# A change to a kernel

A Trainium2 kernel in Tile for eight cores. Each change is traced through the code before it is run; then its result is given, and at the end why.

## The inputs

From the reference program:

~~~python
kernel_name = 'mk_seq_preln_d1_jaxref_r4_dba53b'
~~~

The reference program's inputs, by name, type and shape, before any split over the cores:

~~~text
L0_attn_hidden_states: bfloat16 [8, 1024, 256]
L0_attn_cos: bfloat16 [256, 16]
L0_attn_sin: bfloat16 [256, 16]
L0_attn_wq: bfloat16 [256, 256]
L0_attn_bq: bfloat16 [256]
L0_attn_wk: bfloat16 [256, 256]
L0_attn_wv: bfloat16 [256, 256]
L0_attn_bv: bfloat16 [256]
L0_attn_wo: bfloat16 [256, 256]
L0_attn_bo: bfloat16 [256]
L0_ffn_gate_w: bfloat16 [16, 256]
L0_ffn_Wg: bfloat16 [16, 512, 256]
L0_ffn_Wu: bfloat16 [16, 512, 256]
L0_ffn_Wd: bfloat16 [16, 256, 512]
L0_ffn_Ws_g: bfloat16 [512, 256]
L0_ffn_Ws_u: bfloat16 [512, 256]
L0_ffn_Ws_d: bfloat16 [256, 512]
~~~

## The kernel

This version passes the check below. Parts that the changes do not touch are left out, as marked.

~~~python
from concourse import mybir
import concourse.bass as bass
from concourse.replica_groups import get_cc_xor_peer_info
BF = mybir.dt.bfloat16
F32 = mybir.dt.float32
I32 = mybir.dt.int32
AF = mybir.ActivationFunctionType
OP = mybir.AluOpType
AX = mybir.AxisListType
PSUM = bass.MemoryType.PSUM
ALL = [list(range(8))]
EPS = 1e-5
NT = 8
NE = 16
ENGS = (mybir.EngineType.PE, mybir.EngineType.Activation, mybir.EngineType.DVE, mybir.EngineType.Pool, mybir.EngineType.SP)
CAP = 128
ND = 6
NF = 6
SAFE = 60.0
SEARCH = 5
def input_shard_spec():
    return {"L0_attn_hidden_states": (("core_a", "core_b", "hbm"), None, None)}
def kernel(tc, ins, outs):
    nc = tc.nc
    x_in = ins["L0_attn_hidden_states"]
    wtp_ = tc.tile_pool(name="wtp", bufs=1)
    wtp = wtp_.__enter__()
    const = tc.tile_pool(name="const", bufs=1)
    cp = const.__enter__()
    dram_ = tc.tile_pool(name="dram", bufs=1, space=bass.MemoryType.DRAM)
    dram = dram_.__enter__()
    atc_ = tc.tile_pool(name="atc", bufs=1)
    ac = atc_.__enter__()
    nc.scalar.preload_act_table_set("natural_log_exp_and_others")
    x_sb = ac.tile([128, NT, 256], BF, name="x_sb")
    xr = x_in[0].rearrange("(t p) d -> p t d", p=128)
    wraw = {nm: ac.tile([128, 2, 256], BF, name=f"{nm}_sb") for nm in ("wv", "wo")}
    uS = cp.tile([128, 4, 512], BF, name="uS")
    for i, nm in enumerate(("wk", "wq")):
        wraw[nm] = uS[:, i, :].rearrange("p (k n) -> p k n", k=2)
    def load_w(eng, nm):
        eng.dma_start(wraw[nm][:], ins["L0_attn_" + nm][:, :].rearrange("(k p) n -> p k n", p=128))
    brow = ac.tile([1, 256], BF, name="brow")
    cs_sb = ac.tile([128, 2, 2, 16], BF, name="cs_sb")
    bv_bc = ac.tile([128, 256], BF, name="bv_bc")
    bo_row = ac.tile([1, 256], BF, name="bo_row")
    gw_sb = ac.tile([16, 256], BF, name="gw_sb")
# ... lines 48 to 59 left out
    bo_col = ac.tile([128, 2], BF, name="bo_col")
    nc.sync.dma_start(bo_col[:], ins["L0_attn_bo"][:].rearrange("(k p) -> p k", p=128))
    bo_bc = ac.tile([128, 2, 128], BF, name="bo_bc")
    nc.sync.dma_start(gw_sb[:], ins["L0_ffn_gate_w"][:, :])
    idf = cp.tile([128, 128], F32, name="idf")
# ... lines 65 to 67 left out
    idb = cp.tile([128, 128], BF, name="idb")
    nc.gpsimd.tensor_copy(idb[:], idf[:])
    epsb = cp.tile([128, 1], F32, name="epsb")
    nc.vector.memset(epsb[:], EPS)
    one1 = ac.tile([1, 1], BF, name="one1")
    nc.vector.memset(one1[:], 1.0)
    gS = cp.tile([128, 4, 512], BF, name="gS")
    nc.vector.memset(gS[:, 0, :], 0.0)
    wpad = {}
    for nm in ("wk", "wq"):
        wpad[nm] = ac.tile([128, 2, 16, 32], BF, name=f"{nm}_pad")
        nc.vector.memset(wpad[nm][:], 0.0)
    bpad = ac.tile([1, 20, 32], BF, name="bpad")
    nc.gpsimd.memset(bpad[:], 0.0)
    nc.gpsimd.memset(bpad[:, 16:20, 16:17], 1.0)
    vA = ac.tile([128, NT, 16, 32], BF, name="vA")
    nc.gpsimd.memset(vA[:, :, :, 16:32], 0.0)
    nc.gpsimd.memset(vA[:, :, :, 16:17], 1.0)
    csp = ac.tile([128, 2, 2, 4, 32], BF, name="csp")
    rot = ac.tile([128, 4, 32], BF, name="rot")
    blk4 = ac.tile([128, 4], BF, name="blk4")
# ... lines 89 to 105 left out
    wTg = wtp.tile([128, 2, 17, 512], BF, name="wTg", offset=0)
    wTu = wtp.tile([128, 2, 17, 512], BF, name="wTu", offset=2 * 17 * 1024)
    wTd = wtp.tile([128, 4, 17, 256], BF, name="wTd", offset=4 * 17 * 1024)
    x1 = cp.tile([128, NT, 256], F32, name="x1")
    h2x = cp.tile([128, NT, 288], BF, name="h2x")
    hd = dram.tile([1024, 288], BF, name="hd")
    acc = [dram.tile([1024, 256], F32, name=f"acc{a}") for a in range(2)]
    se = cp.tile([128, 1024], F32, name="se")
    rmh = cp.tile([128, 2], F32, name="rmh")
    h2T = cp.tile([128, 2, 1024], BF, name="h2T")
    gwT = cp.tile([128, 2, 16], BF, name="gwT")
    st = cp.tile([128, NT, 16], F32, name="stk")
    def load_weights(names, e0, n):
        wg, wu, wd = names
        for dst, src in ((wTg, wg), (wTu, wu)):
            for k in range(2):
                nc.sync.dma_start(dst[:, k, e0:e0 + n, :].rearrange("p e f -> p (e f)"), src[:, k * 128:(k + 1) * 128], transpose=True)
        for k in range(4):
            nc.sync.dma_start(wTd[:, k, e0:e0 + n, :].rearrange("p e f -> p (e f)"), wd[:, k * 128:(k + 1) * 128], transpose=True)
    def layernorm(pool, src, t0, n, tag, rstd=True):
        st_ = pool.tile([128, n, 6], F32, name=f"st_{tag}", tag=f"st{n}")
        mv = pool.tile([128, n, 2], F32, name=f"mv_{tag}", tag=f"mv{n}")
        for i in range(n):
            nc.vector.bn_stats(st_[:, i, :], src[:, t0 + i, :])
        for i in range(n):
            nc.vector.bn_aggr(mv[:, i, :], st_[:, i, :])
        rs = pool.tile([128, n], F32, name=f"rs_{tag}", tag=f"rs{n}")
        if rstd:
            ln_rstd(mv, rs)
        return mv, rs
    def ln_rstd(mv, rs):
        nc.scalar.activation(rs[:], mv[:, :, 1], AF.Ln, bias=epsb[:])
        nc.scalar.activation(rs[:], rs[:], AF.Exp, scale=-0.5)
    tri = cp.tile([128, 128], BF, name="tri")
    onesb = cp.tile([128, 128], BF, name="onesb")
    slotc = cp.tile([128, 1], F32, name="slotc")
    grp = cp.tile([128, 8, 16], BF, name="grp")
    nslotc = cp.tile([128, 1], F32, name="nslotc")
    jp = cp.tile([128, 2], F32, name="jp")
    nc.gpsimd.memset(onesb[:], 1.0)
    def routing_consts():
# ... lines 147 to 149 left out
        sl_i = ac.tile([128, 1], I32, name="sl_i")
# ... lines 151 to 153 left out
        grp1 = ac.tile([128, 16], F32, name="grp1")
        nc.vector.tensor_reduce(grp1[:], idf[:].rearrange("p (j e) -> p e j", e=16), AX.X, OP.add)
        nc.gpsimd.tensor_copy(grp[:], grp1[:].unsqueeze(1).broadcast_to([128, 8, 16]))
        jw_i = ac.tile([128, 8, 16], I32, name="jw_i")
        nc.gpsimd.iota(jw_i[:], pattern=[[1, 8], [0, 16]], base=1, channel_multiplier=0)
        jw = ac.tile([128, 128], F32, name="jw")
# ... lines 160 to 163 left out
    with tc.tile_pool(name="att", bufs=1) as ap_, tc.tile_pool(name="pp", bufs=4) as ppool, \
            tc.tile_pool(name="wk", bufs=2) as wk, tc.tile_pool(name="wk1", bufs=1) as wk1, \
            tc.tile_pool(name="sc", bufs=2, space=PSUM) as scp, \
            tc.tile_pool(name="avp", bufs=1, space=PSUM) as avp, \
            tc.tile_pool(name="misc", bufs=1, space=PSUM) as mp:
        def misc(dt=F32):
            return mp.tile([128, 512 if dt == F32 else 1024], dt, name="m_f" if dt == F32 else "m_b", tag="m")
        xn = ap_.tile([128, NT, 256], BF, name="xn")
        xT = ap_.tile([128, 2, 1024], BF, name="xT")
        qT = [ap_.tile([128, 1024], BF, name=f"qT{g}") for g in range(4)]
        kT = [ap_.tile([128, 1024], BF, name=f"kT{g}") for g in range(4)]
        bcol = ap_.tile([128, 2, 4], F32, name="bcol")
        csT = ap_.tile([128, 2, 256], BF, name="csT")
        nmax = ap_.tile([128, 2, 4, 4], F32, name="nmax")
        flag = ap_.tile([1, 1], I32, name="flag")
        att = xn
        def ln1(hf, ln):
            mv, rs = ln
            for i in range(4):
                t = hf * 4 + i
                (nc.gpsimd if i == 3 else nc.vector).tensor_scalar(xn[:, t, :], x_sb[:, t, :], mv[:, i, 0:1], rs[:, i:i + 1],
                                        op0=OP.subtract, op1=OP.mult)
        def ln1_tr(hf, first=False):
            tp = misc(BF)
            for k in range(2):
                for i in range(4):
                    nc.tensor.transpose(tp[:, k * 512 + i * 128:k * 512 + (i + 1) * 128], xn[:, hf * 4 + i, k * 128:(k + 1) * 128], idb[:])
            if first:
                for k in range(2):
                    nc.scalar.copy(xT[:, k, hf * 512:(hf + 1) * 512], tp[:, k * 512:(k + 1) * 512])
            else:
                nc.vector.tensor_copy(xT[:, :, hf * 512:(hf + 1) * 512], tp[:].rearrange("p (k n) -> p k n", k=2))
        def proj_mm(ps, nm, g, hf):
            for k in range(2):
                nc.tensor.matmul(ps, lhsT=wpad[nm][:, k, 4 * g:4 * g + 4, :].rearrange("p h d -> p (h d)"),
                                 rhs=xT[:, k, hf * 512:(hf + 1) * 512], start=(k == 0), stop=(k == 1))
        def proj(g, a, hf):
            dst, nm = ((qT[g], "wq"), (kT[g], "wk"))[a]
            ps = misc()
            proj_mm(ps[:], nm, g, hf)
            nc.vector.tensor_scalar(dst[:, hf * 512:(hf + 1) * 512], ps[:], bcol[:, a, g:g + 1], None, op0=OP.add)
        def cs_tr():
            mb = misc(BF)
            for a in range(2):
                for t in range(2):
                    nc.tensor.transpose(mb[:, a * 256 + t * 128:a * 256 + t * 128 + 128],
                                        csp[:, a, t].rearrange("p h d -> p (h d)"), idb[:])
            nc.vector.tensor_copy(csT[:].rearrange("p a n -> p (a n)"), mb[:, 0:512])
        def rope(g, a):
            dst = (qT, kT)[a][g]
            ps = misc()
            nc.tensor.matmul(ps[:, 0:256], lhsT=rot[:].rearrange("p h d -> p (h d)"), rhs=dst[:, 768:1024], start=True, stop=True)
            t1 = wk1.tile([128, 256], BF, name="t1", tag="t1")
            t2 = wk1.tile([128, 256], BF, name="t2", tag="t2")
            nc.vector.tensor_tensor(t2[:], ps[:, 0:256], csT[:, 1, :], op=OP.mult)
            nc.vector.tensor_tensor(t1[:], dst[:, 768:1024], csT[:, 0, :], op=OP.mult)
            nc.vector.tensor_tensor(dst[:, 768:1024], t1[:], t2[:], op=OP.add)
        def vproj(t0):
            ps = misc()
            for i in range(2):
                for k in range(2):
                    nc.tensor.matmul(ps[:, i * 256:(i + 1) * 256], lhsT=xT[:, k, (t0 + i) * 128:(t0 + i + 1) * 128], rhs=wraw["wv"][:, k, :],
                                     start=(k == 0), stop=(k == 1))
            nc.vector.tensor_tensor(vA[:, t0:t0 + 2, :, 0:16], ps[:].rearrange("p (t h d) -> p t h d", t=2, d=16),
                                    bv_bc[:].rearrange("p (h d) -> p h d", d=16).unsqueeze(1).broadcast_to([128, 2, 16, 16]), op=OP.add)
        sgw = ap_.tile([128, 16], F32, name="sgw")
        xg = ap_.tile([128, NT, 16], F32, name="xg")
        wog = ap_.tile([128, 2, 3, 16], BF, name="wog")
        tmp = {}
        def gate_prep():
            mb = misc(BF)
            for k in range(2):
                nc.tensor.transpose(mb[:, k * 16:k * 16 + 16], gw_sb[:, k * 128:(k + 1) * 128], idb[0:16, 0:16])
            nc.vector.tensor_copy(gwT[:].rearrange("p k e -> p (k e)"), mb[:, 0:32])
        def wo_tr():
            mb = misc(BF)
            for c in range(2):
                for k in range(2):
                    nc.tensor.transpose(mb[:, k * 256 + c * 128:k * 256 + (c + 1) * 128], wraw["wo"][:, c, k * 128:(k + 1) * 128], idb[:])
            woT = tmp["woT"] = wk.tile([128, 2, 256], BF, name="woT", tag="osb")
            nc.vector.tensor_copy(woT[:].rearrange("p k n -> p (k n)"), mb[:, 0:512])
        def wo_gate():
            ps = misc()
            for c in range(2):
                for k in range(2):
                    nc.tensor.matmul(ps[:, c * 16:(c + 1) * 16], lhsT=tmp["woT"][:, k, c * 128:(c + 1) * 128], rhs=gwT[:, k, :],
                                     start=(k == 0), stop=(k == 1))
            for k in range(2):
                nc.tensor.matmul(ps[:, 32:48], lhsT=onesb[:], rhs=gwT[:, k, :], start=(k == 0), stop=(k == 1))
            nc.vector.tensor_copy(sgw[:], ps[:, 32:48])
            r = wk.tile([128, 2, 16], F32, name="wr", tag="wr")
# ... lines 255 to 259 left out
        def x_tr(hf):
            mb = misc(BF)
            for k in range(2):
                for i in range(4):
                    nc.tensor.transpose(mb[:, k * 512 + i * 128:k * 512 + (i + 1) * 128], x_sb[:, hf * 4 + i, k * 128:(k + 1) * 128], idb[:])
            xr_ = tmp["x", hf] = wk.tile([128, 2, 512], BF, name="xr_", tag="sq")
            nc.vector.tensor_copy(xr_[:].rearrange("p k n -> p (k n)"), mb[:])
        def x_gate(hf):
            ps = misc()
            for i in range(4):
                n = 0
                for l in (tmp["x", hf][:, :, i * 128:(i + 1) * 128], bo_bc[:]):
                    for k in range(2):
                        nc.tensor.matmul(ps[:, i * 16:(i + 1) * 16], lhsT=l[:, k, :], rhs=gwT[:, k, :], start=(n == 0), stop=(n == 3))
                        n += 1
            nc.vector.tensor_copy(xg[:, hf * 4:hf * 4 + 4, :].rearrange("p t e -> p (t e)"), ps[:, 0:64])
        sqs = {}
        def square(g, a):
            sq = wk.tile([128, 1024], BF, name="sq", tag="sq")
            src = (qT, kT)[a][g]
            nc.gpsimd.tensor_tensor(sq[:], src[:], src[:], op=OP.mult)
            sqs[(g, a)] = sq
        def norms(g, a):
            sq = sqs.pop((g, a))
            ps = misc()
            for t in range(8):
                nc.tensor.matmul(ps[:, t * 4:t * 4 + 4], lhsT=sq[:, t * 128:(t + 1) * 128], rhs=blk4[:], start=True, stop=True)
            nc.vector.tensor_reduce(nmax[:, a, g, :], ps[:, 0:32].rearrange("p (t h) -> p h t", h=4), AX.X, OP.max)
        fl = {}
        def set_flag_a():
            ps = misc()
            for a in range(2):
                nc.tensor.transpose(ps[0:16, a * 128:(a + 1) * 128], nmax[:, a].rearrange("p g h -> p (g h)"), idf[:])
            n2 = wk1.tile([16, 2], F32, name="n2", tag="n2")
            nc.vector.tensor_reduce(n2[:], ps[0:16, 0:256].rearrange("p (a n) -> p a n", a=2), AX.X, OP.max)
            pr = wk1.tile([16, 1], F32, name="pr", tag="pr")
            nc.vector.tensor_tensor(pr[:], n2[:, 0:1], n2[:, 1:2], op=OP.mult)
            un = wk1.tile([16, 1], BF, name="un", tag="un")
            nc.vector.tensor_scalar(un[:], pr[:], (4.0 * SAFE) ** 2, None, op0=OP.is_le)
            fl["un"] = un
        def set_flag_b():
            ps2 = misc()
            nc.tensor.matmul(ps2[0:1, 0:1], lhsT=fl["un"][:], rhs=one16[:], start=True, stop=True)
            nc.vector.tensor_copy(flag[:], ps2[0:1, 0:1])
        one16 = ap_.tile([16, 1], BF, name="one16")
        nc.gpsimd.memset(one16[:], 1.0)
        one128 = ap_.tile([1, 128], BF, name="one128")
        nc.gpsimd.memset(one128[:], 1.0)
        def soft(qh, lgp, mv, rs):
            t0 = qh * 4
            u = wk.tile([128, 4, 16], F32, name="u", tag="u")
            nc.vector.tensor_tensor(u[:], lgp, xg[:, t0:t0 + 4, :], op=OP.add)
            ms = wk.tile([128, 4, 16], F32, name="ms", tag="ms")
            nc.vector.tensor_tensor(ms[:], mv[:, :, 0:1].broadcast_to([128, 4, 16]), sgw[:].unsqueeze(1).broadcast_to([128, 4, 16]), op=OP.mult)
            nc.vector.tensor_tensor(u[:], u[:], ms[:], op=OP.subtract)
            nc.vector.tensor_tensor(u[:], u[:], rs[:].unsqueeze(2).broadcast_to([128, 4, 16]), op=OP.mult)
            mx = wk.tile([128, 4, 1], F32, name="mx", tag="mx")
            nc.vector.tensor_reduce(mx[:, :, 0], u[:], AX.X, OP.max)
            nc.vector.tensor_tensor(u[:], u[:], mx[:].broadcast_to([128, 4, 16]), op=OP.subtract)
            nc.scalar.activation(u[:], u[:], AF.Exp)
            sm = wk.tile([128, 4, 1], F32, name="sm", tag="sm")
            nc.vector.tensor_reduce(sm[:, :, 0], u[:], AX.X, OP.add)
            nc.vector.reciprocal(sm[:], sm[:])
            nc.vector.tensor_tensor(st[:, t0:t0 + 4, :], u[:], sm[:].broadcast_to([128, 4, 16]), op=OP.mult)
        def score_cols(qh):
            sth = st[:, qh * 4:qh * 4 + 4, :]
            hi = h2x[:, qh * 4:qh * 4 + 4, 256:272]
            nc.gpsimd.tensor_copy(hi, sth)
            nc.gpsimd.tensor_tensor(h2x[:, qh * 4:qh * 4 + 4, 272:288], sth, hi, op=OP.subtract)
        def se_half(qh, ps, eng):
            st8 = wk.tile([128, 4, 8, 16], F32, name="st8", tag="sq")
            nc.vector.tensor_copy(st8[:], st[:, qh * 4:qh * 4 + 4, :].unsqueeze(2).broadcast_to([128, 4, 8, 16]))
            for i in range(4):
                nc.tensor.transpose(ps[:, i * 128:(i + 1) * 128], st8[:, i].rearrange("p j e -> p (j e)"), idf[:])
            eng(se[:, qh * 512:(qh + 1) * 512], ps)
            nc.vector.tensor_reduce(rmh[:, qh:qh + 1], se[:, qh * 512:(qh + 1) * 512], AX.X, OP.max)
        def route_mm(lgp, aT):
            for i in range(4):
                n = 0
                for k in range(2):
                    for j in range(3):
                        nc.tensor.matmul(lgp[:, i, :], lhsT=aT[:, k, i * 128:(i + 1) * 128], rhs=wog[:, k, j, :], start=(n == 0), stop=(n == 5))
                        n += 1
        def store_h2(qh):
            nc.sync.dma_start(hd[qh * 512:(qh + 1) * 512, :].rearrange("(t p) d -> p t d", p=128), h2x[:, qh * 4:qh * 4 + 4, :])
        def post0():
            tl = {}
            def a_tr():
                aT = tl["aT"] = wk1.tile([128, 2, 512], BF, name="aT", tag="aT")
                mb = misc(BF)
                for i in range(4):
                    for k in range(2):
                        nc.tensor.transpose(mb[:, k * 512 + i * 128:k * 512 + i * 128 + 128], att[:, i, k * 128:(k + 1) * 128], idb[:])
                nc.vector.tensor_copy(aT[:].rearrange("p k n -> p (k n)"), mb[:])
            def wo(i2):
                ps = misc()
                for i in range(2):
                    tt = i2 * 2 + i
                    o = ps[:, i * 256:(i + 1) * 256]
                    for k in range(2):
                        nc.tensor.matmul(o, lhsT=tl["aT"][:, k, tt * 128:(tt + 1) * 128], rhs=wraw["wo"][:, k, :], start=(k == 0), stop=False)
                    nc.tensor.matmul(o, lhsT=one128[:], rhs=bo_row[:], start=False, stop=True)
                t0 = i2 * 2
                nc.vector.tensor_tensor(x1[:, t0:t0 + 2, :].rearrange("p t d -> p (t d)"), ps[:],
                                        x_sb[:, t0:t0 + 2, :].rearrange("p t d -> p (t d)"), op=OP.add)
            def ln2():
                tl["ln"] = layernorm(wk, x1, 0, 4, "b0")
            def norm():
                mv, rs = tl["ln"]
                for i in range(4):
                    nc.vector.tensor_scalar(h2x[:, i, 0:256], x1[:, i, :], mv[:, i, 0:1], rs[:, i:i + 1], op0=OP.subtract, op1=OP.mult)
            def route():
                ps = misc()
                lgp = ps[:, 0:64].rearrange("p (t e) -> p t e", e=16)
                route_mm(lgp, tl["aT"])
                soft(0, lgp, *tl["ln"])
                score_cols(0)
            def h_tr():
                mb = misc(BF)
                for i in range(4):
                    for k in range(2):
                        nc.tensor.transpose(mb[:, k * 512 + i * 128:k * 512 + i * 128 + 128], h2x[:, i, k * 128:(k + 1) * 128], idb[:])
                nc.vector.tensor_copy(h2T[:, :, 0:512], mb[:].rearrange("p (k n) -> p k n", k=2))
            def scores():
                ps = misc()
                se_half(0, ps[:], nc.vector.tensor_copy)
                store_h2(0)
            return [a_tr, lambda: wo(0), lambda: wo(1), ln2, norm, h_tr, route, scores]
        def post1(a_part):
            ws, aT, atb = a_part
            nc.vector.tensor_copy(aT[:, 1, :], atb)
            for i in range(4):
                nc.tensor.matmul(ws[:, i // 2, (i % 2) * 256:(i % 2) * 256 + 256], lhsT=aT[:, 1, i * 128:(i + 1) * 128], rhs=wraw["wo"][:, 1, :],
                                 start=False, stop=True, skip_group_check=True)
            lgt = avp.tile([128, 512], F32, name="lgt", tag="av")
            lgp = lgt[:, 0:64].rearrange("p (t e) -> p t e", e=16)
            route_mm(lgp, aT)
            xps = ws[:, 0:2, :].rearrange("p b (t d) -> p (b t) d", t=2)
            mv, rs = layernorm(wk, xps, 0, 4, "b1")
            soft(1, lgp, mv, rs)
            sps = misc()
            se_half(1, sps[:], nc.scalar.copy)
            nmr = wk.tile([128, 4], F32, name="nmr", tag="nmr")
            nc.vector.scalar_tensor_tensor(nmr[:], mv[:, :, 0], -1.0, rs[:], op0=OP.mult, op1=OP.mult)
            for i in range(4):
                nc.scalar.activation(h2x[:, 4 + i, 0:256], xps[:, i, :], AF.Identity, scale=rs[:, i:i + 1], bias=nmr[:, i:i + 1])
            score_cols(1)
            store_h2(1)
            nc.scalar.copy(x1[:, 4:8, :].rearrange("p (b t) d -> p b (t d)", b=2), ws[:, 0:2, :])
            mb = misc(BF)
            for k in range(2):
                for i in range(4):
                    nc.tensor.transpose(mb[:, k * 512 + i * 128:k * 512 + i * 128 + 128], h2x[:, 4 + i, k * 128:(k + 1) * 128], idb[:])
            nc.vector.tensor_copy(h2T[:, :, 512:1024], mb[:].rearrange("p (k n) -> p k n", k=2))
        def shared_gu(j, ft):
            ps = misc()
            for k in range(2):
                nc.tensor.matmul(ps[:], lhsT=(wTg, wTu)[j][:, k, 0, ft * 128:ft * 128 + 128], rhs=h2T[:, k, 0:512],
                                 start=(k == 0), stop=(k == 1))
            nc.vector.tensor_copy((gS, uS)[j][:, ft, :], ps[:])
        tails = []
        def attention(side):
            tiles = [(qh, g, kt, h) for qh in range(2) for g in range(4) for kt in range(8) for h in range(4)]
            queue = []
            cur = {}
            held = []
            def av_step(n):
                while n and queue:
                    (qh, g, kt, h), p, i = queue.pop(0)
                    n -= 1
                    if kt == 0 and h == 0:
                        cur[0] = avp.tile([128, 512], F32, name="av", tag="av")
                    o = cur[0]
                    nc.tensor.matmul(o[h * 32:(h + 1) * 32, :], lhsT=vA[:, kt, 4 * g + h, :], rhs=p[:, i, :],
                                     start=(kt == 0), stop=(kt == 7))
                    if kt == 7 and h == 3:
                        osb = wk.tile([128, 512], BF, name="osb", tag="osb")
                        nc.vector.tensor_copy(osb[:], o[:])
                        tails.append(lambda: finish(qh, g, osb))
                        break
            def finish(qh, g, osb):
                tr = misc(BF)
                for q in range(4):
                    nc.tensor.transpose(tr[:, q * 128:(q + 1) * 128], osb[:, q * 128:(q + 1) * 128], idb[:])
                v = tr[:, 0:512].rearrange("p (q h d) -> p q h d", q=4, h=4)
                rc = wk.tile([128, 4, 4, 1], F32, name="rc", tag="rc")
                nc.vector.reciprocal(rc[:], v[:, :, :, 16:17])
                nc.vector.tensor_tensor(att[:, qh * 4:qh * 4 + 4, g * 64:(g + 1) * 64].rearrange("p q (h d) -> p q h d", d=16),
                                        v[:, :, :, 0:16], rc[:].broadcast_to([128, 4, 4, 16]), op=OP.mult)
            n3 = (len(tiles) + 2) // 3
            for T in range(n3):
                part = tiles[3 * T:3 * T + 3]
                fs = side.get(T, ())
                s = scp.tile([128, 3, 512], F32, name="s", tag="s")
                if not fs or any(getattr(f, "light", False) for f in fs):
                    nc.tensor.matmul(s[:, 0, :], lhsT=idb[:], rhs=xT[:, 0, 0:512], start=True, stop=True)
                for i, (qh, g, kt, h) in enumerate(part):
                    nc.tensor.matmul(s[:, i, :], lhsT=kT[g][h * 32:h * 32 + 32, kt * 128:(kt + 1) * 128],
                                     rhs=qT[g][h * 32:h * 32 + 32, qh * 512:(qh + 1) * 512], start=True, stop=True)
                p = ppool.tile([128, 3, 512], BF, name="p", tag="p")
                n = len(part)
                nc.scalar.activation(p[:, 0:n, :], s[:, 0:n, :], AF.Exp, scale=0.25)
                new = [(x, p, i) for i, x in enumerate(part)]
                av_step(4)
                queue.extend(held)
                held = new
                for f in fs:
                    f()
                if tails and T % 32 not in (1, 2):
                    tails.pop(0)()
            av_step(9)
            ws = scp.tile([128, 3, 512], F32, name="s", tag="s")
            for b in range(2):
                nc.tensor.matmul(ws[:, b, :], lhsT=idb[:], rhs=x_sb[:, 4 + 2 * b:6 + 2 * b, :].rearrange("p t d -> p (t d)"),
                                 start=True, stop=False, skip_group_check=True)
                nc.tensor.matmul(ws[:, b, :].rearrange("p (t d) -> p t d", t=2), lhsT=one128[:], rhs=bo_row[:].unsqueeze(1).broadcast_to([1, 2, 256]),
                                 start=False, stop=False, skip_group_check=True)
            aT = wk1.tile([128, 2, 512], BF, name="aT", tag="aT")
            mb = misc(BF)
            for i in range(4):
                nc.tensor.transpose(mb[:, i * 128:(i + 1) * 128], att[:, 4 + i, 0:128], idb[:])
            nc.vector.tensor_copy(aT[:, 0, :], mb[:, 0:512])
            queue.extend(held)
            av_step(9)
            for i in range(4):
                nc.tensor.matmul(ws[:, i // 2, (i % 2) * 256:(i % 2) * 256 + 256], lhsT=aT[:, 0, i * 128:(i + 1) * 128], rhs=wraw["wo"][:, 0, :],
                                 start=False, stop=False, skip_group_check=True)
            while tails:
                tails.pop(0)()
            wb = scp.tile([128, 3, 1024], BF, name="sb", tag="s")
            for i in range(4):
                nc.tensor.transpose(wb[:, 2, i * 128:(i + 1) * 128], att[:, 4 + i, 128:256], idb[:])
            return ws, aT, wb[:, 2, 0:512]
        def light(f):
            def g():
                f()
            g.light = True
            return g
        def first_pass(side):
            at = (48, 50, 51, 53, 57, 59, 61, 63)
            for t, f, li in zip(at, post0(), (0, 0, 0, 1, 1, 0, 1, 1)):
                side.setdefault(t, []).append(light(f) if li else f)
            t = 64
            for ft in range(4):
                for j in range(2):
                    side.setdefault(t, []).append(lambda j=j, ft=ft: shared_gu(j, ft))
                    t += 2
            return attention(side)
        zer = wk.tile([128, 256], F32, name="zer", tag="sq")
        nc.gpsimd.memset(zer[:], 0.0)
        for a in acc:
            nc.sync.dma_start(a[:].rearrange("(t p) d -> p t d", p=128), zer[:].unsqueeze(1).broadcast_to([128, NT, 256]))
        load_weights((ins["L0_ffn_Ws_g"][:, :], ins["L0_ffn_Ws_u"][:, :], ins["L0_ffn_Ws_d"][:, :]), 0, 1)
        wflat = [ins["L0_ffn_" + nm][:, :, :].rearrange("e f d -> (e f) d") for nm in ("Wg", "Wu", "Wd")]
        for i in range(4):
            load_weights((wflat[0][i * 2048:(i + 1) * 2048, :], wflat[1][i * 2048:(i + 1) * 2048, :], wflat[2][i * 1024:(i + 1) * 1024, :]), 1 + 4 * i, 4)
        with tc.manual_schedule(engines={mybir.EngineType.PE, mybir.EngineType.DVE}):
            ps0 = scp.tile([128, 3, 512], F32, name="s", tag="s")
            m = ps0[:, 2, :]
            for i in range(13):
                wps = misc()
                nc.tensor.matmul(wps[:], lhsT=gS[:, 0, 0:128], rhs=gS[:, 0, :], start=True, stop=True)
            nc.gpsimd.tensor_copy(bpad[:, 0:16, 0:16], brow[:].rearrange("p (h d) -> p h d", d=16))
            for nm in ("wk", "wq"):
                nc.gpsimd.tensor_copy(wpad[nm][:, :, :, 0:16], wraw[nm][:].rearrange("p k (h d) -> p k h d", d=16))
            ln1(0, layernorm(wk, x_sb, 0, 4, "a0"))
            ln_b = layernorm(wk, x_sb, 4, 4, "a1", False)
            for a in range(2):
                for g in range(4):
                    nc.tensor.matmul(m[:, a * 4 + g:a * 4 + g + 1], lhsT=bpad[:, (16 if a else 4 * g):(20 if a else 4 * g + 4), :].rearrange("p h d -> p (h d)"),
                                     rhs=one1[:], start=True, stop=True)
            nc.scalar.copy(bcol[:].rearrange("p a g -> p (a g)"), m[:, 0:8])
            ln1_tr(0, True)
            ln_rstd(*ln_b)
            proj_mm(ps0[:, 0, :], "wk", 0, 0)
            proj_mm(ps0[:, 1, :], "wq", 0, 0)
            nc.vector.tensor_scalar(kT[0][:, 0:512], ps0[:, 0, :], bcol[:, 1, 0:1], None, op0=OP.add)
            nc.scalar.activation(qT[0][:, 0:512], ps0[:, 1, :], AF.Identity, bias=bcol[:, 0, 0:1])
            ln1(1, ln_b)
            late_consts()
            Q, K = 0, 1
            plan = [lambda: vproj(0), lambda: vproj(2), lambda: ln1_tr(1), lambda: proj(0, K, 1), cs_tr, lambda: vproj(4),
# ... lines 542 to 545 left out
                    lambda: rope(1, Q), lambda: proj(3, Q, 1), lambda: rope(2, Q), gate_prep, lambda: rope(3, Q)]
            side0 = {t: [f] for t, f in enumerate(plan)}
            def at(t, f):
                side0.setdefault(t, []).append(f)
            seq = [(g, K) for g in range(4)] + [(g, Q) for g in range(4)]
            for (g, a), ts, tn in zip(seq, (12, 18, 29, 30, 32, 34, 36, 37), (29, 30, 32, 34, 36, 37, 39, 41)):
                at(tn, light(lambda g=g, a=a: norms(g, a)))
                at(ts, lambda g=g, a=a: square(g, a))
            def load_flag():
                tmp["safe"] = nc.values_load(flag[0:1, 0:1], min_val=0, max_val=16, engines=ENGS)
            for t, f in {31: wo_tr, 33: light(wo_gate), 43: light(set_flag_a), 45: light(set_flag_b), 56: light(load_flag),
                         42: lambda: x_tr(0), 44: light(lambda: x_gate(0)), 52: lambda: x_tr(1), 55: light(lambda: x_gate(1)), 66: light(routing_consts)}.items():
                at(t, f)
            part = first_pass(side0)
        post1(part)
        with tc.If(tmp["safe"] < 16):
            for g in range(4):
                for qt in range(8):
                    aug = wk.tile([128, 4, 32], BF, name="aug", tag="aug")
                    nc.vector.memset(aug[:], 0.0)
                    for h in range(4):
                        s = scp.tile([128, 3, 512], F32, name="s", tag="s")
                        for kh in range(2):
                            nc.tensor.matmul(s[:, kh, :], lhsT=qT[g][h * 32:h * 32 + 32, qt * 128:(qt + 1) * 128],
                                             rhs=kT[g][h * 32:h * 32 + 32, kh * 512:(kh + 1) * 512], start=True, stop=True)
                        rmx = wk.tile([128, 1], F32, name="rmx", tag="rmx")
                        nc.vector.tensor_reduce(rmx[:], s[:, 0:2, :].rearrange("p a n -> p (a n)"), AX.X, OP.max)
                        nc.vector.tensor_scalar(aug[:, h, 16:17], rmx[:], -1.0, None, op0=OP.mult)
                    mb = misc(BF)
                    nc.tensor.transpose(mb[:, 0:128], aug[:].rearrange("p h d -> p (h d)"), idb[:])
                    nc.vector.tensor_tensor(qT[g][:, qt * 128:(qt + 1) * 128], qT[g][:, qt * 128:(qt + 1) * 128], mb[:, 0:128], op=OP.add)
            post1(first_pass({}))
    atc_.__exit__(None, None, None)
    with tc.tile_pool(name="moe", bufs=1) as mo, tc.tile_pool(name="mw", bufs=2) as mw, \
            tc.tile_pool(name="gat", bufs=5) as gat, \
            tc.tile_pool(name="psA", bufs=2, space=PSUM) as pa, \
            tc.tile_pool(name="psB", bufs=1, space=PSUM) as pb:
        rm = mo.tile([128, 1], F32, name="rm")
        nc.vector.tensor_tensor(rm[:], rmh[:, 0:1], rmh[:, 1:2], op=OP.max)
        stepw = mo.tile([128, SEARCH], F32, name="stepw")
        for i in range(SEARCH):
            nc.vector.tensor_scalar(stepw[:, i:i + 1], rm[:], 1.001 * 17.0 ** -(i + 1), None, op0=OP.mult)
        lo = mo.tile([128, 1], F32, name="lo0")
        nc.vector.memset(lo[:], 0.0)
        junk = mo.tile([128, 1024], BF, name="junk")
        junk2 = mo.tile([128, 1024], BF, name="junk2")
        x2 = x1
        hS = mo.tile([128, 2, 4, 512], BF, name="hS")
        gps, ups = {}, {}
        def shared_h0(ft):
            gg = mw.tile([128, 512], BF, name="ggs", tag="gg")
            nc.scalar.activation(gg[:], gS[:, ft, :], AF.Gelu)
            nc.gpsimd.tensor_tensor(hS[:, 0, ft, :], gg[:], uS[:, ft, :], op=OP.mult)
        def shared_mm(ft):
            gps[ft] = pa.tile([128, 512], F32, name="gp", tag="gp")
            ups[ft] = pa.tile([128, 512], F32, name="up", tag="up")
            for dst, w in ((gps[ft], wTg), (ups[ft], wTu)):
                for k in range(2):
                    nc.tensor.matmul(dst[:], lhsT=w[:, k, 0, ft * 128:ft * 128 + 128], rhs=h2T[:, k, 512:1024], start=(k == 0), stop=(k == 1))
        def shared_h1(ft):
            gg = mw.tile([128, 512], BF, name="ggs", tag="gg")
            nc.scalar.activation(gg[:], gps[ft][:], AF.Gelu)
            uu = mw.tile([128, 512], BF, name="uu", tag="uu")
            nc.scalar.copy(uu[:], ups[ft][:])
            nc.gpsimd.tensor_tensor(hS[:, 1, ft, :], gg[:], uu[:], op=OP.mult)
        downs = {}
        def shared_down(t):
            downs[t] = pb.tile([128, 256], F32, name="dp", tag="dp")
            for fk in range(4):
                nc.tensor.matmul(downs[t][:], lhsT=hS[:, t // 4, fk, (t % 4) * 128:(t % 4) * 128 + 128], rhs=wTd[:, fk, 0, :], start=(fk == 0), stop=(fk == 3))
        def shared_add(t):
            nc.vector.tensor_tensor(x2[:, t, :], downs[t][:], x1[:, t, :], op=OP.add)
        with tc.manual_schedule(engines={mybir.EngineType.PE, mybir.EngineType.DVE, mybir.EngineType.Activation}):
            shared_mm(0)
            for i in range(SEARCH):
                nthr = mw.tile([128, 1], F32, name="nthr", tag="nthr")
                nc.vector.scalar_tensor_tensor(nthr[:], jp[:, 1:2], stepw[:, i:i + 1], lo[:], op0=OP.mult, op1=OP.subtract)
                thr = mw.tile([128, 1], F32, name="thr", tag="thr")
                nc.vector.scalar_tensor_tensor(thr[:], jp[:, 0:1], stepw[:, i:i + 1], lo[:], op0=OP.mult, op1=OP.add)
                sgn = mw.tile([128, 1], F32, name="sgn", tag="sgn")
                nc.scalar.activation(junk2[:], se[:], AF.Sign, bias=nthr[:], accum_out=sgn[:])
                cnt = mw.tile([128, 1], F32, name="cnt", tag="cnt")
                nc.vector.tensor_scalar(junk[:], se[:], thr[:], None, op0=OP.is_ge, op1=OP.add, accum_out=cnt[:])
                ind = mw.tile([128, 2], BF, name="ind", tag="ind")
                nc.vector.tensor_scalar(ind[:, 0:1], sgn[:], 2.0 * CAP - 1025.5, None, op0=OP.is_ge)
                nc.vector.tensor_scalar(ind[:, 1:2], cnt[:], CAP - 0.5, None, op0=OP.is_ge)
                nn = pb.tile([128, 1], F32, name="nn", tag="sp")
                for k in range(2):
# ... lines 634 to 636 left out
                lo2 = mw.tile([128, 1], F32, name="lo2", tag="lo2")
                nc.vector.scalar_tensor_tensor(lo2[:], nn[:], stepw[:, i:i + 1], lo[:], op0=OP.mult, op1=OP.add)
                lo = lo2
                if i < 2:
                    shared_h0(2 * i)
                    shared_h0(2 * i + 1)
                else:
                    shared_h1(i - 2)
                if i == 0:
# ... lines 646 to 650 left out
            tb = mo.tile([16, 128], F32, name="tb")
            nc.vector.tensor_copy(tb[:], lo[0:16, :].broadcast_to([16, 128]))
            tps = pb.tile([128, 16], F32, name="tps", tag="sp")
# ... lines 654 to 657 left out
            mask = mo.tile([128, NT, 16], BF, name="mask")
            nc.vector.tensor_tensor(mask[:], st[:], tps[:].unsqueeze(1).broadcast_to([128, NT, 16]), op=OP.is_ge)
            csm = pa.tile([128, NT, 16], F32, name="csm", tag="x")
            nc.tensor.matmul(csm[:].rearrange("p t e -> p (t e)"), lhsT=tri[:], rhs=mask[:].rearrange("p t e -> p (t e)"),
                             start=True, stop=False, skip_group_check=True)
            for t in range(NT - 1):
                nc.tensor.matmul(csm[:, t + 1:, :], lhsT=onesb[:], rhs=mask[:, t:t + 1, :].broadcast_to([128, NT - 1 - t, 16]),
                                 start=False, stop=(t == NT - 2), skip_group_check=True)
            v = mo.tile([128, 16, NT], BF, name="v")
            nc.vector.scalar_tensor_tensor(v[:].rearrange("p e t -> p t e"), mask[:], -0.5, csm[:], op0=OP.mult, op1=OP.add)
        def ffn_gu(e, xk):
            hT = mw.tile([128, 4, 128], BF, name="hT", tag="hT")
            gp = pa.tile([128, 4, 128], F32, name="gp", tag="gp")
            up = pa.tile([128, 4, 128], F32, name="up", tag="up")
            for ft in range(4):
                for dst, w in ((gp, wTg), (up, wTu)):
                    for k in range(2):
                        nc.tensor.matmul(dst[:, ft, :], lhsT=w[:, k, e, ft * 128:ft * 128 + 128], rhs=xk[:, k, :], start=(k == 0), stop=(k == 1))
            gg = mw.tile([128, 4, 128], BF, name="gg", tag="gg")
            nc.scalar.activation(gg[:], gp[:], AF.Gelu)
            nc.vector.tensor_tensor(hT[:], gg[:], up[:], op=OP.mult)
            return hT
        selT = mo.tile([128, NE - ND, 1024], BF, name="selT")
        eo = mo.tile([128, NE - ND, 256], BF, name="eo")
        gx, vb, idx = {}, {}, {}
        def gather(e):
            gx[e] = gat.tile([128, 288], BF, name="gx", tag="gx")
            nc.gpsimd.indirect_dma_start(out=gx[e][:], out_offset=None, in_=hd[:, :], in_offset=bass.IndirectOffsetOnAxis(ap=idx[e][:, 0:1], axis=0))
        def fetch_pe(e):
            a = pa.tile([128, 512], F32, name="va", tag="gp") if e < 4 else pb.tile([128, 512], F32, name="va2", tag="sp")
            b = pa.tile([128, 512], F32, name="vb2", tag="up" if e < 4 else "x")
# ... lines 689 to 691 left out
            cn = gat.tile([128, 2], F32, name="cn2", tag="cn2")
            nc.scalar.activation(junk2[:, 0:512], b[:], AF.Sign, bias=nslotc[:], accum_out=cn[:, 1:2])
            nc.vector.tensor_scalar(junk[:, 0:512], a[:], slotc[:], None, op0=OP.is_lt, op1=OP.add, accum_out=cn[:, 0:1])
            idx[e] = mo.tile([128, 1], I32, name=f"idx{e}")
# ... lines 696 to 698 left out
        def fetch(e):
            vb[e] = gat.tile([128, 1024], BF, name="vb", tag="vb")
            nc.sync.dma_start(vb[e][:], vd[e].rearrange("t p -> (t p)").partition_broadcast(128))
            cn = gat.tile([128, 1], F32, name="cn", tag="cn")
            nc.vector.tensor_scalar(junk[:], vb[e][:], slotc[:], None, op0=OP.is_lt, op1=OP.add, accum_out=cn[:])
            idx[e] = mo.tile([128, 1], I32, name=f"idx{e}")
            nc.scalar.copy(idx[e][:], cn[:])
            gather(e)
        xks, wcs, hTs = {}, {}, {}
        def prep(e):
            xp = pa.tile([128, 2, 128], BF, name="xp", tag="x")
            for k in range(2):
                nc.tensor.transpose(xp[:, k, :], gx[e][:, k * 128:(k + 1) * 128], idb[:])
            xks[e] = mw.tile([128, 2, 128], BF, name="xk", tag="xk")
            nc.scalar.copy(xks[e][:], xp[:])
            wcs[e] = gat.tile([128, 1], F32, name="wc", tag="wc")
            nc.vector.tensor_tensor(wcs[e][:], gx[e][:, 256 + e:257 + e], gx[e][:, 272 + e:273 + e], op=OP.add)
        def gate_up(e):
            hTs[e] = ffn_gu(e + 1, xks[e])
        def down(e):
            ps = pb.tile([128, 256], F32, name="dp", tag="dp")
            for fk in range(4):
                nc.tensor.matmul(ps[:], lhsT=hTs[e][:, fk, :], rhs=wTd[:, fk, e + 1, :], start=(fk == 0), stop=(fk == 3))
            if e < ND:
                er = gat.tile([128, 256], F32, name="er", tag="er")
                nc.scalar.activation(er[:], ps[:], AF.Copy, scale=wcs[e][:])
                nc.gpsimd.indirect_dma_start(out=acc[e % 2][:, :], out_offset=bass.IndirectOffsetOnAxis(ap=idx[e][:, 0:1], axis=0),
                                             in_=er[:], in_offset=None, compute_op=OP.add)
            else:
                nc.scalar.activation(eo[:, e - ND, :], ps[:], AF.Copy, scale=wcs[e][:])
                nc.vector.tensor_scalar(selT[:, e - ND, :], vb[e][:], slotc[:], None, op0=OP.is_equal)
        def collect():
            for a in acc:
                nc.gpsimd.dma_start(x2[:], a[:].rearrange("(t p) d -> p t d", p=128), accum_op=OP.add)
# ... lines 733 to 735 left out
        vp = pb.tile([128, 128], BF, name="vp", tag="sp")
        nc.tensor.transpose(vp[:], v[:].rearrange("p e t -> p (e t)"), idb[:])
        vT = mo.tile([128, 128], BF, name="vT")
        nc.vector.tensor_copy(vT[:], vp[:])
        vd = dram.tile([16, 8, 128], BF, name="vd")
# ... lines 741 to 745 left out
        with tc.manual_schedule(engines={mybir.EngineType.PE}):
# ... lines 747 to 762 left out
        y = [mo.tile([128, 256], BF, name=f"y{t}") for t in range(NT)]
        for t in range(NT):
            ps = pa.tile([128, 256], F32, name="yp", tag="x")
# ... lines 766 to 768 left out
        every = [wtp.tile([128, 8, 256], BF, name=f"every{t}", offset=t * 4096) for t in range(NT)]
# ... lines 770 to 789 left out
~~~

## The check

Each version is built for the chip and then run in the instruction-level simulator with its race detector on. The run must end, and the outputs must be finite and agree with the reference within bounds. A version can fail by a data race, a semaphore race, a deadlock, NaN or inf, wrong values, a read of memory that it has not written, or a refusal by the build. The simulator fills memory that was never written with NaN and refuses most reads of bytes that still belong to an earlier tile. Tile gives a tile its slot at its first write; tiles of one tag take their slots in the order in which the code first writes them, while other ready work may be reordered; a deadlock over slots is found when the kernel is built.

## Change 1, to the kernel above

~~~diff
--- before.py
+++ after.py
@@ -300,7 +300,7 @@
         def set_flag_b():
             ps2 = misc()
             nc.tensor.matmul(ps2[0:1, 0:1], lhsT=fl["un"][:], rhs=one16[:], start=True, stop=True)
-            nc.vector.tensor_copy(flag[:], ps2[0:1, 0:1])
+            nc.vector.tensor_scalar(flag[:], ps2[0:1, 0:1], 15.5, None, op0=OP.is_ge)
         one16 = ap_.tile([16, 1], BF, name="one16")
         nc.gpsimd.memset(one16[:], 1.0)
         one128 = ap_.tile([1, 128], BF, name="one128")
@@ -386,11 +386,11 @@
                 store_h2(0)
             return [a_tr, lambda: wo(0), lambda: wo(1), ln2, norm, h_tr, route, scores]
         def post1(a_part):
-            ws, aT, atb = a_part
-            nc.vector.tensor_copy(aT[:, 1, :], atb)
-            for i in range(4):
-                nc.tensor.matmul(ws[:, i // 2, (i % 2) * 256:(i % 2) * 256 + 256], lhsT=aT[:, 1, i * 128:(i + 1) * 128], rhs=wraw["wo"][:, 1, :],
-                                 start=False, stop=True, skip_group_check=True)
+            ws, aT = a_part
+            for k in range(2):
+                for i in range(4):
+                    nc.tensor.matmul(ws[:, i // 2, (i % 2) * 256:(i % 2) * 256 + 256], lhsT=aT[:, k, i * 128:(i + 1) * 128], rhs=wraw["wo"][:, k, :],
+                                     start=False, stop=(k == 1), skip_group_check=True)
             lgt = avp.tile([128, 512], F32, name="lgt", tag="av")
             lgp = lgt[:, 0:64].rearrange("p (t e) -> p t e", e=16)
             route_mm(lgp, aT)
@@ -468,28 +468,25 @@
                 if tails and T % 32 not in (1, 2):
                     tails.pop(0)()
             av_step(9)
+            queue.extend(held)
+            av_step(9)
+            while tails:
+                tails.pop(0)()
+        def wrap():
             ws = scp.tile([128, 3, 512], F32, name="s", tag="s")
+            wb = scp.tile([128, 3, 1024], BF, name="sb", tag="s")
             for b in range(2):
                 nc.tensor.matmul(ws[:, b, :], lhsT=idb[:], rhs=x_sb[:, 4 + 2 * b:6 + 2 * b, :].rearrange("p t d -> p (t d)"),
                                  start=True, stop=False, skip_group_check=True)
                 nc.tensor.matmul(ws[:, b, :].rearrange("p (t d) -> p t d", t=2), lhsT=one128[:], rhs=bo_row[:].unsqueeze(1).broadcast_to([1, 2, 256]),
                                  start=False, stop=False, skip_group_check=True)
             aT = wk1.tile([128, 2, 512], BF, name="aT", tag="aT")
-            mb = misc(BF)
-            for i in range(4):
-                nc.tensor.transpose(mb[:, i * 128:(i + 1) * 128], att[:, 4 + i, 0:128], idb[:])
-            nc.vector.tensor_copy(aT[:, 0, :], mb[:, 0:512])
-            queue.extend(held)
-            av_step(9)
-            for i in range(4):
-                nc.tensor.matmul(ws[:, i // 2, (i % 2) * 256:(i % 2) * 256 + 256], lhsT=aT[:, 0, i * 128:(i + 1) * 128], rhs=wraw["wo"][:, 0, :],
-                                 start=False, stop=False, skip_group_check=True)
-            while tails:
-                tails.pop(0)()
-            wb = scp.tile([128, 3, 1024], BF, name="sb", tag="s")
-            for i in range(4):
-                nc.tensor.transpose(wb[:, 2, i * 128:(i + 1) * 128], att[:, 4 + i, 128:256], idb[:])
-            return ws, aT, wb[:, 2, 0:512]
+            for k in range(2):
+                for i in range(4):
+                    nc.tensor.transpose(wb[:, k, i * 128:(i + 1) * 128], att[:, 4 + i, k * 128:(k + 1) * 128], idb[:])
+            nc.scalar.copy(aT[:, 0, :], wb[:, 0, 0:512])
+            nc.vector.tensor_copy(aT[:, 1, :], wb[:, 1, 0:512])
+            return ws, aT
         def light(f):
             def g():
                 f()
@@ -504,7 +501,7 @@
                 for j in range(2):
                     side.setdefault(t, []).append(lambda j=j, ft=ft: shared_gu(j, ft))
                     t += 2
-            return attention(side)
+            attention(side)
         zer = wk.tile([128, 256], F32, name="zer", tag="sq")
         nc.gpsimd.memset(zer[:], 0.0)
         for a in acc:
@@ -552,29 +549,33 @@
                 at(tn, light(lambda g=g, a=a: norms(g, a)))
                 at(ts, lambda g=g, a=a: square(g, a))
             def load_flag():
-                tmp["safe"] = nc.values_load(flag[0:1, 0:1], min_val=0, max_val=16, engines=ENGS)
+                tmp["safe"] = nc.values_load(flag[0:1, 0:1], min_val=0, max_val=1, engines=ENGS)
+                tc.switch_hint({e: tmp["safe"] for e in ENGS}, n=2, label="guard")
             for t, f in {31: wo_tr, 33: light(wo_gate), 43: light(set_flag_a), 45: light(set_flag_b), 56: light(load_flag),
                          42: lambda: x_tr(0), 44: light(lambda: x_gate(0)), 52: lambda: x_tr(1), 55: light(lambda: x_gate(1)), 66: light(routing_consts)}.items():
                 at(t, f)
-            part = first_pass(side0)
-        post1(part)
-        with tc.If(tmp["safe"] < 16):
-            for g in range(4):
-                for qt in range(8):
-                    aug = wk.tile([128, 4, 32], BF, name="aug", tag="aug")
-                    nc.vector.memset(aug[:], 0.0)
-                    for h in range(4):
-                        s = scp.tile([128, 3, 512], F32, name="s", tag="s")
-                        for kh in range(2):
-                            nc.tensor.matmul(s[:, kh, :], lhsT=qT[g][h * 32:h * 32 + 32, qt * 128:(qt + 1) * 128],
-                                             rhs=kT[g][h * 32:h * 32 + 32, kh * 512:(kh + 1) * 512], start=True, stop=True)
-                        rmx = wk.tile([128, 1], F32, name="rmx", tag="rmx")
-                        nc.vector.tensor_reduce(rmx[:], s[:, 0:2, :].rearrange("p a n -> p (a n)"), AX.X, OP.max)
-                        nc.vector.tensor_scalar(aug[:, h, 16:17], rmx[:], -1.0, None, op0=OP.mult)
-                    mb = misc(BF)
-                    nc.tensor.transpose(mb[:, 0:128], aug[:].rearrange("p h d -> p (h d)"), idb[:])
-                    nc.vector.tensor_tensor(qT[g][:, qt * 128:(qt + 1) * 128], qT[g][:, qt * 128:(qt + 1) * 128], mb[:, 0:128], op=OP.add)
-            post1(first_pass({}))
+            first_pass(side0)
+        for safe in tc.Switch(tmp["safe"], 2, hint="guard"):
+            if safe:
+                post1(wrap())
+            else:
+                for g in range(4):
+                    for qt in range(8):
+                        aug = wk.tile([128, 4, 32], BF, name="aug", tag="aug")
+                        nc.vector.memset(aug[:], 0.0)
+                        for h in range(4):
+                            s = scp.tile([128, 3, 512], F32, name="s", tag="s")
+                            for kh in range(2):
+                                nc.tensor.matmul(s[:, kh, :], lhsT=qT[g][h * 32:h * 32 + 32, qt * 128:(qt + 1) * 128],
+                                                 rhs=kT[g][h * 32:h * 32 + 32, kh * 512:(kh + 1) * 512], start=True, stop=True)
+                            rmx = wk.tile([128, 1], F32, name="rmx", tag="rmx")
+                            nc.vector.tensor_reduce(rmx[:], s[:, 0:2, :].rearrange("p a n -> p (a n)"), AX.X, OP.max)
+                            nc.vector.tensor_scalar(aug[:, h, 16:17], rmx[:], -1.0, None, op0=OP.mult)
+                        mb = misc(BF)
+                        nc.tensor.transpose(mb[:, 0:128], aug[:].rearrange("p h d -> p (h d)"), idb[:])
+                        nc.vector.tensor_tensor(qT[g][:, qt * 128:(qt + 1) * 128], qT[g][:, qt * 128:(qt + 1) * 128], mb[:, 0:128], op=OP.add)
+                first_pass({})
+                post1(wrap())
     atc_.__exit__(None, None, None)
     with tc.tile_pool(name="moe", bufs=1) as mo, tc.tile_pool(name="mw", bufs=2) as mw, \
             tc.tile_pool(name="gat", bufs=5) as gat, \
~~~

### Trace

1. The diff, hunk by hunk.
- `set_flag_b`: the PSUM-to-`flag` copy becomes `is_ge 15.5`; touches `ps2` (tag "m") and `flag` [1,1] I32.
- `post1`: unpacks two values; the `wo` matmuls run for k = 0 and 1 into `ws` banks 0 and 1; the `atb` copy is gone.
- End of `attention`: drains queue and tails there; a new `wrap()` makes `ws`, `wb` (tag "s", 2 slots) and `aT`, with transposes into `wb` banks 0 and 1.
- `first_pass`: no return value.
- `load_flag`: max 1, plus `tc.switch_hint`.
- The tail: `post1` once per branch, inside `tc.Switch(tmp["safe"], 2, hint="guard")`.

2. Is the flag value right? `un` is [16,1] with 1.0 where the bound holds, so `ps2[0:1, 0:1]` is the sum over 16 rows: 16 when all hold, 15 or less otherwise. 16 ≥ 15.5 gives 1; 15 gives 0. VectorE takes one PSUM input and writes SBUF, with the constant as an immediate, so the operands are legal. `flag` receives 0 or 1, which agrees with `max_val=1` and with 2 cases. Case 1 is the one under `if safe`, so the sense matches the old `< 16` guard.

3. Is `tmp["safe"]` set before the Switch? `load_flag` is at T = 56, `set_flag_b` at 45 and `set_flag_a` at 43. There are 2·4·8·4 = 256 tiles and n3 = 258 // 3 = 86, so T runs 0..85 and 56 is reached. `first_pass(side0)` is called before the `for safe` line, so the Python name exists. The load reads `flag` after its DVE write, a dependency through a tile.

4. Does `attention` still finish all its tiles? At T = 0, `av_step(4)` finds an empty queue and three tiles go into `held`. At T = 1 the queue gets those three after the step. At a middle trip, T = 43, up to four are taken and three are added. A step that hits `kt == 7 and h == 3` breaks, leaving a few over, and the surplus of one per trip recovers them. At T = 85 `part` has one tile, index 255; `held` from T = 84 (252..254) is queued. The first `av_step(9)` takes these three and any remainder. Then `queue.extend(held)` adds tile 255 and the second `av_step(9)` takes it. It has qh = 1, g = 3, kt = 7, h = 3, so it copies `o` to `osb` and appends its tail. `while tails` runs `finish`, which writes `att[:, 4:8, 192:256]`. The lambda's `qh, g, osb` belong to that call, which broke at once, so they are not rebound.

5. Does `wrap` read `att` early? Its k = 0 transposes read columns 0:128 (g = 0, 1) and k = 1 reads 128:256 (g = 2, 3). All `finish` calls for qh = 1 are traced before `attention` returns, and `wrap` is called after. The old version needed its split only to overlap work; the new one waits on the `finish` writes through `att`'s tracked accesses. Moving out of `manual_schedule` removes a fixed order on PE and DVE, but each read here names its tile.

6. Slots of tag "s". Each tile is 3 banks, 2 slots, 6 banks; "av" and "m" take one each, 8 in all. `wb` is [128, 3, 1024] BF, 6144 bytes, equal to `s`. Can `ws` and `wb` both be held? The last attention tiles T = 84 and 85 are released after their Exp reads. `ws` is written first by the `idb` matmuls, then `wb` by transposes; both slots are then live. Nothing later in `post1` asks for "s": it uses "av" (`lgt`) and "m". No cycle. In the unsafe branch the aug loop's `s` tiles and all of `first_pass({})` come before `wrap`, so the same end state holds.

7. Accumulation in `ws`. For b = 0 the `idb` matmul has `start=True` over 512 columns of bank 0, then the `bo_row` matmul adds with `start=False`. For b = 1 the same happens in bank 1. The Trainium skill on PSUM says a first matmul clears bits of its own 2 KiB bank only, so bank 1 does not disturb bank 0. Then `post1` at k = 0, i = 0 adds into bank 0 columns 0:256; i = 3 into bank 1 columns 256:512; k = 1 repeats with `stop=True`. The sum is x + bias + both halves, the same terms as before. The `wb` transposes clear bits only in `wb`'s banks, another slot.

8. PSUM concurrency in `wb`. `nc.scalar.copy` reads bank 0 and `nc.vector.tensor_copy` reads bank 1. Does PE's k = 1 writing collide with ScalarE's read of bank 0? Banks differ: row k of `wb` is 1024 × 2 = 2048 bytes. Each pair of bf16 outputs is unit step and even, so the transpose lands at its own addresses. Both copies write disjoint halves of `aT`, SBUF BF, which is legal.

9. `aT`, tag "aT", one slot. `post0`'s `aT` is last read in `route` at T = 61 or later trips, before `wrap` writes the new one. In the unsafe branch `post0` of the second pass takes the slot and `wrap` takes it next. `post1` reads `aT[:, k, ...]` for both k and `route_mm` reads both halves, all filled by `wrap`.

10. What do later phases need from the branches? `se[:, 512:1024]`, `rmh[:, 1:2]`, `st[:, 4:8]`, `h2x[:, 4:8]`, `hd` upper half, `x1[:, 4:8]` and `h2T[:, :, 512:1024]` are all written by `post1`. Formerly it ran unconditionally; now case 1 and case 0 both call it, so no path leaves these bytes unwritten. The lower halves come from `post0` in the first pass, and the unsafe branch rewrites them before its `post1`, together with `gS` and `uS` from `shared_gu` at t = 64..78.

11. Scope: the `for safe` line stands inside the `with` that holds `att`, `wk`, `scp`, `avp` and `mp`, and before `atc_.__exit__`, so `x_sb`, `bo_row` and `wraw["wo"]` live. `wrap` and `light` are at the same level as `post1`, and both names are defined before use.

12. `tc.switch_hint` and `tc.Switch`: the Trainium skill does not say how these behave. The hint is given for the same five engines as the load, with n = 2 and a label matching `hint="guard"`. One point stays open: the hint is issued at T = 56 with SP and PE mid-stream, and it is used once. The bodies of `late_consts`, `routing_consts` and `wo_gate` are partly left out and are not altered.

13. Weighing. No printed line yields an unordered access, a missing write or a slot cycle. The riskiest access is the pair `ws`/`wb` holding both "s" slots within a branch, closed by `post1` asking in PSUM only for tags "av" and "m". The remaining risk lies in the new control-flow calls. The forecast is that the version passes.

Verdict before the run: it passes the check (chance of passing: 80 in 100).

### Result

The version passed the check.

## Why change 1 passed

A near version deadlocked:

~~~text
concourse.bass_interp.DeadlockException: Deadlock detected!
Tile s_1848 (needed by I-1849, InstMatmult from kernel.py::572) is waiting for a slot of tag 's' (without tag= or offset=, a tile's tag is its name) of pool 'sc' (bufs=2); all of that tag's slots are held by s_1812, sb_1839.
Tile aug_1904 (needed by I-1905, InstMemset from kernel.py::568) is waiting for a slot of tag 'aug' (without tag= or offset=, a tile's tag is its name) of pool 'wk' (bufs=2); all of that tag's slots are held by aug_1846, aug_1875.
If the tiles on a line above must be live at the same time, raise bufs= for their tag or give some of them another tag.
[cut]
~~~

From that version to this one (the hunks that bear on the fault; 2 others are left out):

~~~diff
--- before.py
+++ after.py
@@ -469,5 +469,11 @@
                     tails.pop(0)()
             av_step(9)
+            queue.extend(held)
+            av_step(9)
+            while tails:
+                tails.pop(0)()
+        def wrap():
             ws = scp.tile([128, 3, 512], F32, name="s", tag="s")
+            wb = scp.tile([128, 3, 1024], BF, name="sb", tag="s")
             for b in range(2):
                 nc.tensor.matmul(ws[:, b, :], lhsT=idb[:], rhs=x_sb[:, 4 + 2 * b:6 + 2 * b, :].rearrange("p t d -> p (t d)"),
@@ -476,19 +482,10 @@
                                  start=False, stop=False, skip_group_check=True)
             aT = wk1.tile([128, 2, 512], BF, name="aT", tag="aT")
-            mb = misc(BF)
-            for i in range(4):
-                nc.tensor.transpose(mb[:, i * 128:(i + 1) * 128], att[:, 4 + i, 0:128], idb[:])
-            nc.vector.tensor_copy(aT[:, 0, :], mb[:, 0:512])
-            queue.extend(held)
-            av_step(9)
-            for i in range(4):
-                nc.tensor.matmul(ws[:, i // 2, (i % 2) * 256:(i % 2) * 256 + 256], lhsT=aT[:, 0, i * 128:(i + 1) * 128], rhs=wraw["wo"][:, 0, :],
-                                 start=False, stop=False, skip_group_check=True)
-            while tails:
-                tails.pop(0)()
-            wb = scp.tile([128, 3, 1024], BF, name="sb", tag="s")
-            for i in range(4):
-                nc.tensor.transpose(wb[:, 2, i * 128:(i + 1) * 128], att[:, 4 + i, 128:256], idb[:])
-            return ws, aT, wb[:, 2, 0:512]
+            for k in range(2):
+                for i in range(4):
+                    nc.tensor.transpose(wb[:, k, i * 128:(i + 1) * 128], att[:, 4 + i, k * 128:(k + 1) * 128], idb[:])
+            nc.scalar.copy(aT[:, 0, :], wb[:, 0, 0:512])
+            nc.vector.tensor_copy(aT[:, 1, :], wb[:, 1, 0:512])
+            return ws, aT
         def light(f):
             def g():
@@ -558,8 +555,8 @@
                          42: lambda: x_tr(0), 44: light(lambda: x_gate(0)), 52: lambda: x_tr(1), 55: light(lambda: x_gate(1)), 66: light(routing_consts)}.items():
                 at(t, f)
-            part = first_pass(side0)
+            first_pass(side0)
         for safe in tc.Switch(tmp["safe"], 2, hint="guard"):
             if safe:
-                post1(part)
+                post1(wrap())
             else:
                 for g in range(4):
@@ -578,5 +575,6 @@
                         nc.tensor.transpose(mb[:, 0:128], aug[:].rearrange("p h d -> p (h d)"), idb[:])
                         nc.vector.tensor_tensor(qT[g][:, qt * 128:(qt + 1) * 128], qT[g][:, qt * 128:(qt + 1) * 128], mb[:, 0:128], op=OP.add)
-                post1(first_pass({}))
+                first_pass({})
+                post1(wrap())
     atc_.__exit__(None, None, None)
     with tc.tile_pool(name="moe", bufs=1) as mo, tc.tile_pool(name="mw", bufs=2) as mw, \
~~~

The place where it could most easily have broken is tag "s" of pool `sc`, which has two slots. The unsafe arm's first PE work takes a new `s` for the row maxima, so at least one slot must be able to come free for it in that arm.

In the passing version `first_pass(side0)` ends with `while tails:`, leaving no live "s" tile. `ws` and `wb` are made inside `wrap()`, and each arm calls it itself: `post1(wrap())` under `if safe`, and again after `first_pass({})`. The aug loop and the second attention therefore run before any `ws` exists in their arm.

The near version built `ws` and `wb` at the end of `attention`, before the Switch, and passed them as `part`. Only the safe arm, `post1(part)`, used them. In its message tile s_1848 waits while s_1812 and sb_1839 hold both slots. The second is `wb`, the only tile named "sb" in the printed code, and the first is `ws`, the last tile named "s" made before it; both still have a reader to come, in `post1(part)`. The aug wait likely follows from the blocked `s` work.

The deciding rule comes from the message: a tile waits while all of its tag's slots are held. The starting version had the same tiles but ran `post1(part)` before `tc.If`, so their readers preceded the aug loop.

On a chip. No chip run of this version is shown, and a pass in the simulator leaves that open.

The trace in hindsight. Step 6 decided it, with "in the unsafe branch the aug loop's `s` tiles and all of `first_pass({})` come before `wrap`"; the near version's message confirms that this order matters.

Step 4 recounts correctly: at T = 85 `av_step(4)` runs before `queue.extend(held)`, so 252..254 join the queue then, as stated, and tile 255 is `held`. Its "surplus of one per trip" also holds, 4 against 3.

Step 12's doubt about `tc.switch_hint` and `tc.Switch` was a guess left open; the pass settles that the build and simulator accept them. Which arm the run took is not shown.

To carry over. When work moves into the arms of a Switch, check that no tile made before it holds a slot that an arm needs while that tile's reader stands only in another arm.
